# A change to a kernel

A Trainium2 kernel in raw Bass. Each change is traced through the code before it is run; then its result is given, and at the end why.

## The inputs

The reference program's inputs, by name, type and shape:

~~~text
L0_attn_normalized_resid_pre: float32 [16, 512, 128]
L0_attn_Qs: float32 [16, 128, 64]
L0_attn_Qbs: float32 [16, 64]
L0_attn_Ks: float32 [16, 128, 64]
L0_attn_Kbs: float32 [16, 64]
L0_attn_Vs: float32 [16, 128, 64]
L0_attn_Vbs: float32 [16, 64]
L0_attn_O: float32 [16, 64, 128]
L0_attn_Ob: float32 [128]
L0_ffn_w_gate: float32 [352, 128]
L0_ffn_w_up: float32 [352, 128]
L0_ffn_w_down: float32 [128, 352]
~~~

## The kernel

This version passes the check below. Parts that the changes do not touch are left out, as marked.

~~~python
import concourse.bass as bass
from concourse import mybir
from contextlib import ExitStack
def preln_block_kernel(nc, x, wq, bq, wk, bk, wv, bv, wo, bo, w_gate, w_up, w_down, out):
    f32, f32r, i32 = mybir.dt.float32, mybir.dt.float32r, mybir.dt.int32
    bf16 = mybir.dt.bfloat16
    ALU, ACT, AX = mybir.AluOpType, mybir.ActivationFunctionType, mybir.AxisListType
    NB, SEQ, D = x.shape
    NH, _, DH = wq.shape
    NI = w_gate.shape[0]
# ... lines 11 to 17 stand in the diff
    EPS, MASKED = 1e-5, -1e30
    ROUND = 1.5 * 2 ** 22
    SHRINK = 1 - 2.0 ** -22
    EXPONENT = 0x7F800000
# ... lines 22 to 31 stand in the diff
    TURNS = NB // 2 - 1
    xv = x.rearrange("b (j p) d -> b p j d", p=P)
    ov = out.rearrange("b (j p) d -> (b j) p d", p=P)
    ctx = ExitStack()
    with ctx:
        def sb(name, shape, dt=f32):
            return ctx.enter_context(nc.sbuf_tensor(name, shape, dt))
        def sem(name):
            return ctx.enter_context(nc.semaphore(name))
        wq_in = sb("wq_in", [P, NH, DH])
        wk_in = sb("wk_in", [P, NH, DH])
# ... lines 43 to 51 left out
        ident = sb("ident", [P, P])
        diff = sb("diff", [P, P])
        unit0 = sb("unit0", [1, P])
        mask = sb("mask", [P, SEQ], bf16)
# ... lines 56 to 58 left out
        a_hi = sb("a_hi", [P, NH, P], f32r)
        a_lo = sb("a_lo", [P, NH, P], f32r)
        va_hi = sb("va_hi", [P, NH * DH], f32r)
        va_lo = sb("va_lo", [P, NH * DH], f32r)
        wgT = sb("wgT", [P, NI])
        wuT = sb("wuT", [P, NI])
        wdT = sb("wdT", [P, len(ICH), D])
        x_in = sb("x_in", [P, 2, NT, D])
        xstat = sb("xstat", [P, NT, 6])
        xmv = sb("xmv", [P, NT, 2])
        xvar = sb("xvar", [P, NT])
        xrstd = sb("xrstd", [P, NT])
# ... lines 71 to 85 stand in the diff
        fstat = sb("fstat", [P, 6])
        fmv = sb("fmv", [P, 2])
        fvar = sb("fvar", [P, 1])
        frstd = sb("frstd", [P, 1])
        fn = sb("fn", [P, D])
        xq = sb("xq", [P, D])
        xqT = sb("xqT", [P, P])
        th = sb("th", [P, NI])
        ha = sb("ha", [P, NI])
        hh = sb("hh", [P, NI])
        hq = sb("hq", [P, NI])
        hqT = sb("hqT", [P, len(ICH), P])
        y_out = sb("y_out", [P, 2, D])
        q_max = sb("q_max", [P, HBLK])
        q_scale = sb("q_scale", [P, HBLK])
        q_rec = sb("q_rec", [P, HBLK])
# ... lines 102 to 109 stand in the diff
        consts_set, diff_set = sem("consts_set"), sem("diff_set")
        dve_set = sem("dve_set")
        qk_done, qa_set, ka_set = sem("qk_done"), sem("qa_set"), sem("ka_set")
# ... lines 113 to 129 stand in the diff
        gate_done, tanh_done, gate_taken = sem("gate_done"), sem("tanh_done"), sem("gate_taken")
        up_done, h_done, hquant = sem("up_done"), sem("h_done"), sem("hquant")
        ht_done, ht_taken, down_done, y_done = sem("ht_done"), sem("ht_taken"), sem("down_done"), sem("y_done")
        stored = [sem("stored0"), sem("stored1")]
# ... lines 134 to 136 left out
            def due(self, lead, limit, every=1, phase=0):
                n = self.t + lead - phase
                if n % every:
                    return None
                k = n // every
                if self.turn is None and not 0 <= k < limit:
                    return None
                return k
# ... lines 145 to 148 left out
        def wait(eng, s, sm, k, every=1, each=1):
            if s.turn is None:
                if k > 0:
                    eng.wait_ge(sm, each * k)
            else:
                assert k > 0
                eng.wait_ge(sm, s.n(k, every, each))
        def wait_alone(eng, s, sm, k, every=1, each=1):
            wait(eng, s, sm, k, every, each)
            eng.sem_inc(passed, 1)
        def walk(eng, do):
            for t in range(-LOAD, 0):
                do(Slot(t))
            with eng.Fori(0, TURNS) as turn:
                for t in range(PERIOD):
                    do(Slot(t, turn))
            for t in range(TURNS * PERIOD, HEADS):
                do(Slot(t))
        def ring_users(s):
            users = []
# ... lines 169 to 198 stand in the diff
        passes = -len(first_turn) % RING
        users_seen, ring_at = [], {}
        for t in [*PRO, *range(PERIOD), *range(TURNS * PERIOD, HEADS)]:
            for user in ring_users(Slot(t, 0 if 0 <= t < PERIOD else None)):
                ring_at[t, user[0]] = len(users_seen)
# ... lines 204 to 214 stand in the diff
                at -= RING
            if at < 0:
                return
            t, (_, k, sm, every) = users_seen[at]
            if s.turn is None and 0 <= t < PERIOD:
                k += (TURNS - 1) * PERIOD // every
            wait(nc.tensor, s, sm, k + 1, every)
        in_turn = len(first_turn) + passes
        begin = ring_at[0, "S0"]
        for n in range(1, 2 * RING + 1):
# ... lines 225 to 228 left out
        def _(sp):
            sp.sem_inc(stored[0], 16)
            sp.sem_inc(stored[1], 16)
            for dst, src in ((wq_in, wq), (wk_in, wk), (wv_in, wv)):
                sp.dma_start(dst[:, :, :], src.rearrange("h d k -> d h k")).then_inc(ld_w, 16)
            for dst, src in ((bq_row, bq), (bk_row, bk), (bv_row, bv)):
                sp.dma_start(dst[:, :], src.rearrange("(o h) k -> o (h k)", o=1)).then_inc(ld_w, 16)
            sp.dma_start(wo_sb[:, :, :], wo.rearrange("(p a) k d -> (a k) p d", a=2)).then_inc(ld_w, 16)
            sp.dma_start(bo_col[:, :], bo.rearrange("(d o) -> d o", o=1)).then_inc(ld_w, 16)
            for dst, src in ((wg_in, w_gate), (wu_in, w_up)):
                for c, (a, m) in enumerate(ICH):
                    sp.dma_start(dst[0:m, c, :], src[a:a + m, :]).then_inc(ld_f, 16)
            sp.dma_start(wd_in[:, :], w_down).then_inc(ld_f, 16)
            def do(s):
                b = s.due(LOAD, NB, NH)
# ... lines 244 to 257 stand in the diff
                    wait_alone(sp, s, y_done, f + 1, 4)
                    sp.dma_start(dst, y_out[:, f % 2, :]).then_inc(stored[f % 2], 16)
            walk(sp, do)
            sp.wait_ge(stored[0], 16 * (TILES // 2 + 1))
            sp.wait_ge(stored[1], 16 * (TILES // 2 + 1))
        @block.gpsimd
        def _(pool):
            nc.gpsimd.memset(ident[:, :], 1.0)
            nc.gpsimd.memset(half_pow[:, :], -0.5)
            nc.gpsimd.memset(unit0[:, :], 0.0)
            nc.gpsimd.memset(mask[:, :], 0.0)
            pool.drain()
            nc.gpsimd.memset(unit0[0:1, 0:1], 1.0)
            nc.gpsimd.affine_select(ident[:, :], ident[:, :], pattern=[[-1, P]], compare_op=ALU.is_equal,
                                    fill=0.0, base=0, channel_multiplier=1)
            nc.gpsimd.affine_select(mask[:, SEQ - P:SEQ], mask[:, SEQ - P:SEQ], pattern=[[-1, P]],
                                    compare_op=ALU.is_ge, fill=MASKED, base=0, channel_multiplier=1)
            pool.drain()
            nc.gpsimd.tensor_copy(diff[:, :], ident[:, :])
            pool.drain()
            nc.gpsimd.memset(diff[0:1, :], -1.0)
            pool.drain()
            nc.gpsimd.memset(diff[:, 0:1], 0.0)
# ... lines 281 to 287 stand in the diff
                    wait_alone(pool, s, x_stats, b + 1, NH)
                    nc.gpsimd.tensor_scalar(xvar[:, :], xmv[:, :, 1], EPS, None, ALU.add)
                    pool.drain()
                    nc.gpsimd.tensor_tensor(xrstd[:, :], xvar[:, :], half_pow[:, :], ALU.pow).then_inc(x_rstd, 1)
                if f is not None:
                    wait_alone(pool, s, f_stats, f + 1, 4)
                    nc.gpsimd.tensor_scalar(fvar[:, :], fmv[:, 1:2], EPS, None, ALU.add)
# ... lines 295 to 307 stand in the diff
            for p in range(NPAIR + 1):
                if p < NPAIR:
                    act.wait_ge(qk_done, p + 1)
                    if p >= 2:
                        act.wait_ge(am_done, p - 1)
                    nc.scalar.activation(qa[:, p % 2, :], qk_bank[p % 2][:, 0:P], ACT.Copy,
                                         scale=DH ** -0.5).then_inc(qa_set, 1)
                if p >= 1:
                    act.wait_ge(am_done, p)
                    for a in range(2):
                        last = nc.scalar.activation(a_hi[:, 2 * p - 2 + a, :], am_bank[(p - 1) % 2][a][:, 0:P],
                                                    ACT.Copy)
                    last.then_inc(ahi_set, 1)
            for n in range(2):
                act.wait_ge(vw_done, n + 1)
                nc.scalar.activation(va_hi[:, 512 * n:512 * n + 512], qk_bank[n][:, :],
# ... lines 324 to 339 stand in the diff
                        nc.scalar.activation(dst[:, :], bank_of(s, kind)[:, 0:NI], ACT.Copy).then_inc(wt_taken, 1)
                    act.wait_ge(wt_done, 3)
# ... lines 342 to 396 stand in the diff
                    nc.scalar.activation(attnT[:, :], acc[:, :], ACT.Identity,
                                         bias=bo_col[:, 0:1]).then_inc(attn_taken, 1)
            walk(act, do)
        @block.vector
        def _(dve):
            def blocks(ap):
                return ap.rearrange("p (n k) -> p n k", k=BLK)
            def over_block(ap, m, nb):
                return ap.rearrange("p (n o) -> p n o", o=1).to_broadcast([m, nb, BLK])
            def fp4_scale(src, m, nb):
                nc.vector.tensor_reduce(q_max[0:m, 0:nb], blocks(src), AX.X, ALU.max, apply_absolute_value=True)
                dve.drain()
                nc.vector.tensor_scalar(q_scale[0:m, 0:nb], q_max[0:m, 0:nb], 1.0 / 6.0, 1e-12, ALU.mult, ALU.max)
                dve.drain()
                nc.vector.reciprocal(q_rec[0:m, 0:nb], q_scale[0:m, 0:nb])
                dve.drain()
            def fp4_units(src, m, nb):
# ... lines 414 to 417 left out
                dve.drain()
                nc.vector.tensor_scalar(e.bitcast(i32), y.bitcast(i32), EXPONENT, None, ALU.bitwise_and)
                dve.drain()
                nc.vector.tensor_scalar(e, e, 1.0, None, ALU.max)
                dve.drain()
            def fp4_round(dst, m, nb):
                n = nb * BLK
                y, e = q_y[0:m, 0:n], q_e[0:m, 0:n]
                nc.vector.scalar_tensor_tensor(y, e, ROUND, y, ALU.mult, ALU.add)
                dve.drain()
                nc.vector.scalar_tensor_tensor(y, e, -ROUND, y, ALU.mult, ALU.add)
# ... lines 429 to 437 stand in the diff
                    if p >= 2:
                        dve.wait_ge(am_done, p - 1)
                    nc.vector.tensor_copy(ka[:, p % 2, :], qk_bank[p % 2][:, P:2 * P]).then_inc(ka_set, 1)
                if p >= 1:
                    dve.wait_ge(ahi_set, p)
                    for a in range(2):
                        last = nc.vector.tensor_tensor(a_lo[:, 2 * p - 2 + a, :], am_bank[(p - 1) % 2][a][:, 0:P],
                                                       a_hi[:, 2 * p - 2 + a, :].bitcast(f32), ALU.subtract)
                    last.then_inc(alo_set, 1)
# ... lines 447 to 451 left out
            pieces = [(m, w[0:m, c, :], XBLK) for w in (wg_in, wu_in) for c, (a, m) in enumerate(ICH)]
            pieces.append((P, wd_in[:, :], HBLK))
            def do(s):
                if s.turn is None and 0 <= s.t - WQUANT < len(pieces):
                    m, w, nb = pieces[s.t - WQUANT]
                    dve.wait_ge(ld_f, 16 * len(pieces))
                    dve.drain()
# ... lines 459 to 492 stand in the diff
                    nc.vector.tensor_tensor(x1[:, b % 2, :, :], bank_of(s, "fin")[:, :].rearrange("p (j d) -> p j d", d=D),
                                            x_in[:, b % 2, :, :], ALU.add).then_inc(x1_done, 1)
                f = s.due(FDOWN, TILES, 4)
                if f is not None:
                    wait(dve, s, down_done, f + 1, 4)
# ... lines 498 to 503 stand in the diff
                    fp4_units(fn[:, :], P, XBLK)
                if f1 is not None:
                    wait(dve, s, h_done, f1 + 1, 4)
                    fp4_scale(hh[:, :], P, HBLK)
                if f2 is not None:
                    wait(dve, s, ht_done, f2, 4)
                    fp4_round(hq[:, :], P, HBLK).then_inc(hquant, 1)
# ... lines 511 to 517 stand in the diff
                    wait(dve, s, xhi_done, b + 1, NH)
                    nc.vector.tensor_tensor(x_lo[:, b % 2, :], bank_of(s, "xT")[:, :], x_hi[:, b % 2, :].bitcast(f32),
                                            ALU.subtract).then_inc(xlo_done, 1)
                row_max(2)
                f = s.due(FUP, TILES, 4)
                if f is not None:
                    wait(dve, s, tanh_done, f + 1, 4)
                    nc.vector.scalar_tensor_tensor(ha[:, :], th[:, :], 1.0, bank_of(s, "gate")[:, 0:NI], ALU.add,
                                                   ALU.mult).then_inc(gate_taken, 1)
                    wait(dve, s, gate_taken, f + 1, 4)
                    wait(dve, s, up_done, f + 1, 4)
                    nc.vector.scalar_tensor_tensor(hh[:, :], ha[:, :], 0.5, bank_of(s, "up")[:, 0:NI], ALU.mult,
# ... lines 530 to 536 stand in the diff
                    for j in range(NT):
                        last = nc.vector.bn_aggr(xmv[:, j, :], xstat[:, j, :])
                    last.then_inc(x_stats, 1)
                b = s.due(XNORM, NB, NH)
                if b is not None:
                    wait(dve, s, x_rstd, b + 1, NH)
                    wait(dve, s, xt_done, b, NH)
                    for j in range(NT):
                        last = nc.vector.tensor_scalar(xn[:, j, 1:D], x_in[:, b % 2, j, 1:D], xmv[:, j, 0:1],
                                                       xrstd[:, j:j + 1], ALU.subtract, ALU.mult)
                    last.then_inc(x_normed, 1)
                fs = s.due(FSCALE, TILES, 4)
                if fs is not None:
# ... lines 550 to 552 left out
                    dve.drain()
                    fp4_scale(fn[:, :], P, XBLK)
                if fq is not None:
                    wait(dve, s, xqt_done, fq, 4)
                    fp4_round(xq[:, :], P, XBLK).then_inc(f_quant, 1)
# ... lines 558 to 560 left out
                if f is not None:
                    if f % NT == 0:
                        wait(dve, s, x1_done, f // NT + 1, NH)
                    nc.vector.bn_stats(fstat[:, :], x1[:, f // NT % 2, f % NT, :])
                    dve.drain()
# ... lines 566 to 568 left out
        def _(pe):
            def split3(dst, st, mv):
                nc.tensor.matmul(dst, st[0], mv[0], start=True, stop=False)
                nc.tensor.matmul(dst, st[0], mv[1], start=False, stop=False)
                return nc.tensor.matmul(dst, st[1], mv[0], start=False, stop=True)
            pe.wait_ge(ld_w, 16 * 8)
            pe.wait_ge(consts_set, 1)
            for p in range(NPAIR + 1):
                if p < NPAIR:
# ... lines 578 to 580 left out
                    for w, row, at in ((wq_in, bq_row, 0), (wk_in, bk_row, P)):
                        nc.tensor.matmul(qk_bank[p % 2][:, at:at + P], w[:, 2 * p:2 * p + 2, :], diff[:, :],
                                         start=True, stop=False)
                        last = nc.tensor.matmul(qk_bank[p % 2][:, at:at + P], row[0:1, P * p:P * p + P],
                                                unit0[0:1, :], start=False, stop=True)
                    last.then_inc(qk_done, 1)
                if p >= 1:
# ... lines 588 to 591 left out
                    for a in range(2):
                        last = nc.tensor.matmul(am_bank[(p - 1) % 2][a][:, 0:P],
                                                qa[DH * a:DH * a + DH, (p - 1) % 2, :],
                                                ka[DH * a:DH * a + DH, (p - 1) % 2, :], start=True, stop=True)
                    last.then_inc(am_done, 1)
# ... lines 597 to 600 left out
                                 start=False, stop=True).then_inc(vw_done, 1)
            pe.wait_ge(alo_set, NPAIR)
# ... lines 603 to 653 stand in the diff
                        wait_bank_free(s, kind)
                        for c, (a, m) in enumerate(ICH):
                            last = nc.tensor.transpose(bank_of(s, kind)[:, a:a + m], w[0:m, c, :], ident[0:m, 0:m])
                        last.then_inc(wt_done, 1)
                    wait_bank_free(s, "wd")
                    for c, (a, m) in enumerate(ICH):
# ... lines 660 to 683 stand in the diff
                    wait_bank_free(s, "down")
                    for c, (a, m) in enumerate(ICH):
# ... lines 686 to 698 stand in the diff
                    wait_bank_free(s, "xT")
                    for j in range(NT):
                        last = nc.tensor.transpose(bank_of(s, "xT")[:, P * j:P * j + P], xn[:, j, :], ident[:, :])
                    last.then_inc(xt_done, 1)
                vc = s.due(VPROJ, NB * NH)
                if vc is not None and vc % NH < 2 * NT:
                    vb, c = vc // NH, vc % NH
                    j, n = c // 2, c % 2
                    if c == 0:
                        wait(pe, s, xlo_done, vb + 1, NH)
# ... lines 709 to 740 stand in the diff
                    if p % NPAIR == 0:
# ... lines 742 to 747 stand in the diff
def kernel(**inputs):
    import numpy as _np
# ... lines 750 to 754 left out
    for name in _INS:
        a = _np.ascontiguousarray(inputs[name])
        arrays[f"in_{name}"] = a
        args.append(nc.dram_tensor(f"in_{name}", a.shape, _mybir.dt.from_np(a.dtype), kind="ExternalInput").ap())
# ... lines 759 to 762 left out
~~~

## The check

Each version is built for the chip and then run in the instruction-level simulator with its race detector on. The run must end, and the outputs must be finite and agree with the reference within bounds. A version can fail by a data race, a semaphore race, a deadlock, NaN or inf, wrong values, a read of memory that it has not written, or a refusal by the build. The simulator fills memory that was never written with NaN and refuses most reads of bytes that still belong to an earlier tile.

## Change 1, to the kernel above

~~~diff
--- before.py
+++ after.py
@@ -11,7 +11,7 @@
     P = 128
     NT = SEQ // P
     NPAIR = NH // 2
-    HEADS, PAIRS, GROUPS, TILES = NB * NH, NB * NPAIR, NB * NH // 4, NB * NT
+    HEADS, PAIRS, TILES = NB * NH, NB * NPAIR, NB * NT
     ICH = [(a, min(P, NI - a)) for a in range(0, NI, P)]
     BLK = 16
     XBLK, HBLK = D // BLK, NI // BLK
@@ -22,10 +22,12 @@
     S_CHUNKS = [[(3, 0, 512)], [(2, 0, 384), (0, 384, 128)], [(1, 0, 256)]]
     T_CHUNKS = [[(0, 0, 512)], [(1, 0, 384), (3, 384, 128)], [(2, 0, 256)]]
     CHUNK_AT, CHUNK_LEN = [0, 512, 1024], [512, 512, 256]
-    P_AT = {j: CHUNK_AT[c] + o for c, ch in enumerate(T_CHUNKS) for j, o, _ in ch}
+    S_AT = {i: CHUNK_AT[c] + o for c, ch in enumerate(S_CHUNKS) for i, o, _ in ch}
+    T_AT = {j: CHUNK_AT[c] + o for c, ch in enumerate(T_CHUNKS) for j, o, _ in ch}
     PLEN = sum(CHUNK_LEN)
-    FIN, OPROJ, ZT, PV, SCORE, MAXT, MAXS, PROJ = 22, 23, 24, 25, 26, 30, 31, 33
-    VPROJ, XT, XNORM, XSTAT, LOAD = 34, 35, 36, 37, 39
+    POOL_TILES = [0, 1]
+    FIN, OPROJ, PVB, PVA, PT, NORM, EXP, SCORE, PROJ = 22, 24, 25, 26, 27, 28, 29, 30, 32
+    VPROJ, XT, XNORM, XSTAT, LOAD = 33, 34, 35, 36, 38
     FSTAT, FSCALE, FQUANT, FUP, FH1, FH2, FTR, FDOWN = 7, 6, 5, 4, 3, 2, 1, 0
     WQUANT, WT = -16, -8
     PERIOD = 2 * NH
@@ -71,15 +73,14 @@
         xn = sb("xn", [P, NT, D])
         x_hi = sb("x_hi", [P, 2, SEQ], f32r)
         x_lo = sb("x_lo", [P, 2, SEQ], f32r)
-        q_hi = sb("q_hi", [P, 8, SEQ], f32r)
-        q_lo = sb("q_lo", [P, 8, SEQ], f32r)
-        v1 = sb("v1", [P, 2, NT, NH, DH + 1])
-        rowmax = sb("rowmax", [P, 2, 4 * NT])
-        negmax = sb("negmax", [4 * NT, 2, P], f32r)
-        junk = sb("junk", [P, 2, NT, SEQ], bf16)
-        probs = sb("probs", [P, 2, PLEN])
-        rsum = sb("rsum", [P, NT])
-        zn = sb("zn", [P, 2, NT, 2 * DH])
+        q_hi = sb("q_hi", [P, 4, SEQ], f32r)
+        q_lo = sb("q_lo", [P, 4, SEQ], f32r)
+        v1 = sb("v1", [P, 2, NT, NH, DH])
+        sc = sb("sc", [P, 4, PLEN])
+        negmax = sb("negmax", [P, 4, NT])
+        rsum = sb("rsum", [P, 4, NT])
+        rinv = sb("rinv", [P, 4, NT])
+        pT = sb("pT", [P, 4, PLEN])
         zT = sb("zT", [P, 2, SEQ])
         attnT = sb("attnT", [P, SEQ])
         x1 = sb("x1", [P, 2, NT, D])
@@ -102,8 +103,8 @@
         q_y = sb("q_y", [P, NI])
         q_e = sb("q_e", [P, NI])
         bank = [ctx.enter_context(nc.psum_tensor(f"bank{i}", [P, 512], f32)) for i in range(8)]
-        RING = 7
-        acc = bank[7]
+        RING = 6
+        z_bank, acc = bank[6:8]
         qk_bank, am_bank = bank[0:2], [bank[2:4], bank[4:6]]
         passed = sem("passed")
         ld_w, ld_f = sem("ld_w"), sem("ld_f")
@@ -113,17 +114,18 @@
         am_done, ahi_set, alo_set = sem("am_done"), sem("ahi_set"), sem("alo_set")
         vw_done, vahi_set, valo_set = sem("vw_done"), sem("vahi_set"), sem("valo_set")
         wquant, wt_done, wt_taken = sem("wquant"), sem("wt_done"), sem("wt_taken")
-        x_loaded, x_stats, x_rstd, x_normed = sem("x_loaded"), sem("x_stats"), sem("x_rstd"), sem("x_normed")
+        x_loaded = [sem("x_loaded0"), sem("x_loaded1")]
+        x_stats, x_rstd, x_normed = sem("x_stats"), sem("x_rstd"), sem("x_normed")
         xt_done, xhi_done, xlo_done = sem("xt_done"), sem("xhi_done"), sem("xlo_done")
         v_done, v_taken = sem("v_done"), sem("v_taken")
         proj_done, qhi_done, qlo_done = sem("proj_done"), sem("qhi_done"), sem("qlo_done")
         s_done = [sem(f"s_done{c}") for c in range(3)]
         s_maxed = [sem(f"s_maxed{c}") for c in range(3)]
-        maxt_done, neg_done, neg_placed = sem("maxt_done"), sem("neg_done"), sem("neg_placed")
-        t_done = [sem(f"t_done{c}") for c in range(3)]
-        exp_done = [sem(f"exp_done{c}") for c in range(3)]
-        masked, pv_done, z_normed = sem("masked"), sem("pv_done"), sem("z_normed")
-        zt_done, zt_taken, o_done, attn_taken = sem("zt_done"), sem("zt_taken"), sem("o_done"), sem("attn_taken")
+        exp_done, r_done = sem("exp_done"), sem("r_done")
+        p_normed = [sem("p_normed_pool"), sem("p_normed_dve")]
+        pt_done = [sem(f"pt_done{c}") for c in range(3)]
+        pt_taken = [sem(f"pt_taken{c}") for c in range(3)]
+        z_done, zt_taken, o_done, attn_taken = sem("z_done"), sem("zt_taken"), sem("o_done"), sem("attn_taken")
         fin_done, x1_done = sem("fin_done"), sem("x1_done")
         f_stats, f_rstd, f_quant = sem("f_stats"), sem("f_rstd"), sem("f_quant")
         xqt_done, xqt_taken = sem("xqt_done"), sem("xqt_taken")
@@ -169,30 +171,27 @@
             def add(kind, k, sm, every=1):
                 if k is not None:
                     users.append((kind, k, sm, every))
-            hs, ht, fd = s.due(MAXS, HEADS), s.due(SCORE, HEADS), s.due(FUP, TILES, 4)
+            hs, hp, fd = s.due(SCORE, HEADS), s.due(PT, HEADS), s.due(FUP, TILES, 4)
             if s.t == WT:
                 for n, kind in enumerate(("wg", "wu", "wd")):
                     add(kind, n, wt_taken)
             add("S0", hs, s_maxed[0])
             add("fin", s.due(FIN, NB, NH, NH - 1), x1_done, NH)
-            add("T0", ht, exp_done[0])
-            add("xqT", fd, xqt_taken, 4)
+            add("P0", hp, pt_taken[0])
             add("hqT", s.due(FTR, TILES, 4), ht_taken, 4)
             add("down", s.due(FDOWN, TILES, 4), y_done, 4)
             add("S1", hs, s_maxed[1])
-            add("maxT", s.due(MAXT, GROUPS, 4, 3), neg_done, 4)
+            add("P1", hp, pt_taken[1])
+            add("proj", s.due(PROJ, HEADS), qlo_done)
             add("xT", s.due(XT, NB, NH), xlo_done, NH)
             vc = s.due(VPROJ, NB * NH)
             if vc is not None and vc % NH < 2 * NT:
                 add("v", vc // NH * 2 * NT + vc % NH, v_taken, 2)
-            add("proj", s.due(PROJ, HEADS), qlo_done)
-            add("T1", ht, exp_done[1])
             add("S2", hs, s_maxed[2])
+            add("xqT", fd, xqt_taken, 4)
             add("gate", fd, gate_taken, 4)
-            add("z", s.due(PV, HEADS), z_normed)
+            add("P2", hp, pt_taken[2])
             add("up", fd, h_done, 4)
-            add("T2", ht, exp_done[2])
-            add("zT", s.due(ZT, PAIRS, 2, 1), zt_taken, 2)
             return users
         PRO = range(-LOAD, 0)
         first_turn = [(t, user) for t in range(PERIOD) for user in ring_users(Slot(t, 0))]
@@ -204,11 +203,8 @@
                 users_seen.append((t, user))
             if t in range(4, 4 + 3 * passes, 3):
                 users_seen.append((t, None))
-        def bank_of(s, kind, before=0):
-            t = s.t - before
-            if s.t >= TURNS * PERIOD > t:
-                t -= (TURNS - 1) * PERIOD
-            return bank[ring_at[t, kind] % RING]
+        def bank_of(s, kind):
+            return bank[ring_at[s.t, kind] % RING]
         def wait_bank_free(s, kind):
             at = ring_at[s.t, kind] - RING
             while at >= 0 and users_seen[at][1] is None:
@@ -244,14 +240,7 @@
                 if b is not None:
                     src = xv[b] if s.turn is None else xv[s.n(b, NH) & (NB - 1)]
                     wait_alone(sp, s, x1_done, b - 1, NH)
-                    sp.dma_start(x_in[:, b % 2, :, :], src).then_inc(x_loaded, 16)
-                g = s.due(MAXT, GROUPS, 4, 3)
-                if g is not None:
-                    wait_alone(sp, s, neg_done, g + 1, 4)
-                    wait(sp, s, qlo_done, 4 * g + 4, 1)
-                    at = 4 * (g % 2)
-                    sp.dma_start(q_lo[0:1, at:at + 4, :].bitcast(f32),
-                                 negmax[:, g % 2, :].bitcast(f32)).then_inc(neg_placed, 16)
+                    sp.dma_start(x_in[:, b % 2, :, :], src).then_inc(x_loaded[b % 2], 16)
                 f = s.due(FDOWN, TILES, 4)
                 if f is not None:
                     dst = ov[f] if s.turn is None else ov[s.n(f, 4)]
@@ -281,7 +270,7 @@
             pool.drain()
             pool.sem_inc(consts_set, 1)
             def do(s):
-                h = s.due(SCORE, HEADS)
+                h = s.due(NORM, HEADS)
                 b = s.due(XSTAT, NB, NH)
                 f = s.due(FSTAT, TILES, 4)
                 if b is not None:
@@ -295,13 +284,11 @@
                     pool.drain()
                     nc.gpsimd.tensor_tensor(frstd[:, :], fvar[:, :], half_pow[:, 0:1], ALU.pow).then_inc(f_rstd, 1)
                 if h is not None:
-                    for c, chunk in enumerate(T_CHUNKS):
-                        wait_alone(pool, s, exp_done[c], h + 1)
-                        for j, _, _ in chunk:
-                            blk = probs[:, h % 2, P_AT[j]:P_AT[j] + P]
-                            last = nc.gpsimd.affine_select(blk, blk, pattern=[[1, P]], compare_op=ALU.is_ge,
-                                                           fill=0.0, base=0, channel_multiplier=-1)
-                    last.then_inc(masked, 1)
+                    wait_alone(pool, s, r_done, h + 1)
+                    for i in POOL_TILES:
+                        p = sc[:, h % 4, S_AT[i]:S_AT[i] + P * (i + 1)]
+                        last = nc.gpsimd.tensor_scalar(p, p, rinv[:, h % 4, i:i + 1], None, ALU.mult)
+                    last.then_inc(p_normed[0], 1)
             walk(pool, do)
         @block.scalar
         def _(act):
@@ -324,16 +311,26 @@
                                      ACT.Copy).then_inc(vahi_set, 1)
             def do(s):
                 fd, ft = s.due(FUP, TILES, 4), s.due(FTR, TILES, 4)
-                h = s.due(SCORE, HEADS)
+                he, ht = s.due(EXP, HEADS), s.due(PT, HEADS)
                 def exp(c):
-                    if h is None:
+                    if he is None:
                         return
-                    wait(act, s, t_done[c], h + 1)
+                    wait(act, s, s_maxed[c], he + 1)
+                    for i, _, m in S_CHUNKS[c]:
+                        p = sc[:, he % 4, S_AT[i]:S_AT[i] + m]
+                        last = nc.scalar.activation(p, p, ACT.Exp, scale=-1.0, bias=negmax[:, he % 4, i:i + 1],
+                                                    accum_out=rsum[:, he % 4, i:i + 1])
+                    if c == 2:
+                        last.then_inc(exp_done, 1)
+                def take_probs(c):
+                    if ht is None:
+                        return
                     if c == 0:
-                        wait(act, s, pv_done, h - 1)
+                        wait(act, s, z_done, ht // 2 - 1, 2)
+                    wait(act, s, pt_done[c], ht + 1)
                     at, m = CHUNK_AT[c], CHUNK_LEN[c]
-                    nc.scalar.activation(probs[:, h % 2, at:at + m], bank_of(s, f"T{c}")[:, 0:m],
-                                         ACT.Exp).then_inc(exp_done[c], 1)
+                    nc.scalar.activation(pT[:, ht % 4, at:at + m], bank_of(s, f"P{c}")[:, 0:m],
+                                         ACT.Copy).then_inc(pt_taken[c], 1)
                 if s.t == WT:
                     for n, (kind, dst) in enumerate((("wg", wgT), ("wu", wuT))):
                         act.wait_ge(wt_done, n + 1)
@@ -342,55 +339,53 @@
                     for c, (a, m) in enumerate(ICH):
                         last = nc.scalar.activation(wdT[0:m, c, :], bank_of(s, "wd")[0:m, P * c:P * c + P], ACT.Copy)
                     last.then_inc(wt_taken, 1)
-                b = s.due(OPROJ, NB, NH, NH - 1)
-                if fd is not None:
-                    wait(act, s, xqt_done, fd + 1, 4)
-                    wait(act, s, up_done, fd, 4)
-                    nc.scalar.activation(xqT[:, :], bank_of(s, "xqT")[:, 0:P], ACT.Copy).then_inc(xqt_taken, 1)
+                take_probs(0)
                 if ft is not None:
                     wait(act, s, ht_done, ft + 1, 4)
                     wait(act, s, down_done, ft, 4)
                     nc.scalar.activation(hqT[:, 0:2, :], bank_of(s, "hqT")[:, 0:2 * P], ACT.Copy)
                     m = ICH[2][1]
-                    nc.scalar.activation(hqT[0:m, 2, :], bank_of(s, "hqT")[0:m, 2 * P:3 * P], ACT.Copy).then_inc(ht_taken, 1)
+                    nc.scalar.activation(hqT[0:m, 2, :], bank_of(s, "hqT")[0:m, 2 * P:3 * P],
+                                         ACT.Copy).then_inc(ht_taken, 1)
                 exp(0)
-                g = s.due(MAXT, GROUPS, 4, 3)
-                if g is not None:
-                    wait(act, s, maxt_done, g + 1, 4)
-                    wait(act, s, neg_placed, g - 1, 4, 16)
-                    nc.scalar.activation(negmax[:, g % 2, :], bank_of(s, "maxT")[0:4 * NT, 0:P], ACT.Copy,
-                                         scale=-1.0).then_inc(neg_done, 1)
+                take_probs(1)
+                hp = s.due(PROJ, HEADS)
+                if hp is not None:
+                    wait(act, s, proj_done, hp + 1)
+                    wait(act, s, s_done[2], hp - 3)
+                    nc.scalar.activation(q_hi[:, hp % 4, :], bank_of(s, "proj")[:, :], ACT.Copy).then_inc(qhi_done, 1)
                 xb = s.due(XT, NB, NH)
                 if xb is not None:
                     wait(act, s, xt_done, xb + 1, NH)
-                    wait(act, s, t_done[2], NH * (xb - 1))
+                    wait(act, s, s_done[2], NH * (xb - 1))
                     nc.scalar.activation(x_hi[:, xb % 2, :], bank_of(s, "xT")[:, :], ACT.Copy).then_inc(xhi_done, 1)
                 vc = s.due(VPROJ, NB * NH)
                 if vc is not None and vc % NH < 2 * NT:
                     vb, c = vc // NH, vc % NH
                     wait(act, s, v_done, 2 * NT * vb + c + 1, 2)
                     if c == 0:
-                        wait(act, s, pv_done, NH * (vb - 1))
+                        wait(act, s, z_done, NPAIR * (vb - 1), 2)
                     j, n = c // 2, c % 2
-                    nc.scalar.activation(v1[:, vb % 2, j, NH // 2 * n:NH // 2 * (n + 1), 0:DH],
+                    nc.scalar.activation(v1[:, vb % 2, j, NH // 2 * n:NH // 2 * (n + 1), :],
                                          bank_of(s, "v")[:, :].rearrange("p (h k) -> p h k", k=DH),
                                          ACT.Copy).then_inc(v_taken, 1)
-                hp = s.due(PROJ, HEADS)
-                if hp is not None:
-                    wait(act, s, proj_done, hp + 1)
-                    wait(act, s, t_done[2], hp - 7)
-                    nc.scalar.activation(q_hi[:, hp % 8, :], bank_of(s, "proj")[:, :], ACT.Copy).then_inc(qhi_done, 1)
                 exp(1)
+                p = s.due(PVB, PAIRS, 2, 1)
+                if p is not None:
+                    wait(act, s, z_done, p + 1, 2)
+                    wait(act, s, o_done, p - 1, 2)
+                    nc.scalar.activation(zT[:, p % 2, :], z_bank[:, :], ACT.Copy).then_inc(zt_taken, 1)
                 if fd is not None:
+                    wait(act, s, xqt_done, fd + 1, 4)
+                    wait(act, s, up_done, fd, 4)
+                    nc.scalar.activation(xqT[:, :], bank_of(s, "xqT")[:, 0:P], ACT.Copy).then_inc(xqt_taken, 1)
                     wait(act, s, gate_done, fd + 1, 4)
                     wait(act, s, gate_taken, fd, 4)
-                    nc.scalar.activation(th[:, :], bank_of(s, "gate")[:, 0:NI], ACT.Tanh, scale=0.5).then_inc(tanh_done, 1)
+                    nc.scalar.activation(th[:, :], bank_of(s, "gate")[:, 0:NI], ACT.Tanh,
+                                         scale=0.5).then_inc(tanh_done, 1)
+                take_probs(2)
                 exp(2)
-                p = s.due(ZT, PAIRS, 2, 1)
-                if p is not None:
-                    wait(act, s, zt_done, p + 1, 2)
-                    wait(act, s, o_done, p - 1, 2)
-                    nc.scalar.activation(zT[:, p % 2, :], bank_of(s, "zT")[:, :], ACT.Copy).then_inc(zt_taken, 1)
+                b = s.due(OPROJ, NB, NH, NH - 1)
                 if b is not None:
                     wait(act, s, o_done, NPAIR * (b + 1), 2)
                     wait(act, s, fin_done, b, NH)
@@ -429,9 +424,7 @@
                 dve.drain()
                 return nc.vector.tensor_tensor(blocks(dst), blocks(y), over_block(q_scale[0:m, 0:nb], m, nb),
                                                ALU.mult)
-            nc.vector.memset(xn[:, :, 0:1], 1.0)
-            nc.vector.memset(v1[:, 0, :, :, DH:DH + 1], 1.0)
-            nc.vector.memset(v1[:, 1, :, :, DH:DH + 1], 1.0).then_inc(dve_set, 1)
+            nc.vector.memset(xn[:, :, 0:1], 1.0).then_inc(dve_set, 1)
             for p in range(NPAIR + 1):
                 if p < NPAIR:
                     dve.wait_ge(qa_set, p + 1)
@@ -459,34 +452,23 @@
                     fp4_scale(w, m, nb)
                     fp4_units(w, m, nb)
                     fp4_round(w, m, nb).then_inc(wquant, 1)
-                h = s.due(MAXS, HEADS)
+                hr, h = s.due(NORM, HEADS), s.due(SCORE, HEADS)
+                if hr is not None:
+                    wait(dve, s, exp_done, hr + 1)
+                    nc.vector.reciprocal(rinv[:, hr % 4, :], rsum[:, hr % 4, :]).then_inc(r_done, 1)
                 def row_max(c):
                     if h is None:
                         return
-                    g = h // 4
-                    if c == 0 and h % 4 == 0:
-                        wait(dve, s, maxt_done, g - 1, 4)
+                    if c == 0:
+                        wait(dve, s, pt_done[2], h - 3)
                     wait_alone(dve, s, s_done[c], h + 1)
                     for i, at, m in S_CHUNKS[c]:
-                        col = NT * (h % 4) + i
                         last = nc.vector.tensor_tensor_reduce(
-                            out=junk[:, h % 2, i, 0:m], in0=bank_of(s, f"S{c}")[:, at:at + m],
-                            in1=mask[:, SEQ - m:SEQ], scale=1.0, scalar=-3e38, op0=ALU.add, op1=ALU.max,
-                            accum_out=rowmax[:, g % 2, col:col + 1])
+                            out=sc[:, h % 4, S_AT[i]:S_AT[i] + m], in0=bank_of(s, f"S{c}")[:, at:at + m],
+                            in1=mask[:, SEQ - m:SEQ], scale=-1.0, scalar=3e38, op0=ALU.add, op1=ALU.min,
+                            accum_out=negmax[:, h % 4, i:i + 1])
                     last.then_inc(s_maxed[c], 1)
                 row_max(0)
-                hz = s.due(ZT, HEADS)
-                if hz is not None:
-                    wait(dve, s, pv_done, hz + 1)
-                    if hz % 2 == 0:
-                        wait(dve, s, zt_done, hz // 2 - 1, 2)
-                    z = bank_of(s, "z", PV - ZT)[:, 0:NT * (DH + 1)].rearrange("p (j k) -> p j k", k=DH + 1)
-                    nc.vector.reciprocal(rsum[:, :], z[:, :, DH])
-                    dve.drain()
-                    at = DH * (hz % 2)
-                    nc.vector.tensor_tensor(zn[:, hz // 2 % 2, :, at:at + DH], z[:, :, 0:DH],
-                                            rsum[:, :].rearrange("p (j o) -> p j o", o=1).to_broadcast([P, NT, DH]),
-                                            ALU.mult).then_inc(z_normed, 1)
                 b = s.due(FIN, NB, NH, NH - 1)
                 if b is not None:
                     wait(dve, s, fin_done, b + 1, NH)
@@ -498,6 +480,13 @@
                     wait(dve, s, stored[f % 2], f // 2 + 1, 8, 16)
                     nc.vector.tensor_tensor(y_out[:, f % 2, :], bank_of(s, "down")[:, 0:D], x1[:, f // NT % 2, f % NT, :],
                                             ALU.add).then_inc(y_done, 1)
+                if hr is not None:
+                    wait(dve, s, r_done, hr + 1)
+                    for i in range(NT):
+                        if i not in POOL_TILES:
+                            p = sc[:, hr % 4, S_AT[i]:S_AT[i] + P * (i + 1)]
+                            last = nc.vector.tensor_scalar(p, p, rinv[:, hr % 4, i:i + 1], None, ALU.mult)
+                    last.then_inc(p_normed[1], 1)
                 row_max(1)
                 fq, f1, f2 = s.due(FQUANT, TILES, 4), s.due(FH1, TILES, 4), s.due(FH2, TILES, 4)
                 if fq is not None:
@@ -511,7 +500,7 @@
                 hp = s.due(PROJ, HEADS)
                 if hp is not None:
                     wait(dve, s, qhi_done, hp + 1)
-                    nc.vector.tensor_tensor(q_lo[:, hp % 8, :], bank_of(s, "proj")[:, :], q_hi[:, hp % 8, :].bitcast(f32),
+                    nc.vector.tensor_tensor(q_lo[:, hp % 4, :], bank_of(s, "proj")[:, :], q_hi[:, hp % 4, :].bitcast(f32),
                                             ALU.subtract).then_inc(qlo_done, 1)
                 b = s.due(XT, NB, NH)
                 if b is not None:
@@ -530,7 +519,7 @@
                                                    ALU.mult).then_inc(h_done, 1)
                 b = s.due(XSTAT, NB, NH)
                 if b is not None:
-                    wait(dve, s, x_loaded, b + 1, NH, 16)
+                    wait(dve, s, x_loaded[b % 2], b // 2 + 1, 2 * NH, 16)
                     for j in range(NT):
                         nc.vector.bn_stats(xstat[:, j, :], x_in[:, b % 2, j, :])
                     dve.drain()
@@ -603,51 +592,42 @@
             pe.wait_ge(valo_set, 2)
             pe.wait_ge(dve_set, 1)
             def do(s):
-                hs, ht, hp, hv = (s.due(n, HEADS) for n in (MAXS, SCORE, PROJ, PV))
-                def max_scores(c):
+                hs, ht, hp = s.due(SCORE, HEADS), s.due(PT, HEADS), s.due(PROJ, HEADS)
+                fd, ft, fy = s.due(FUP, TILES, 4), s.due(FTR, TILES, 4), s.due(FDOWN, TILES, 4)
+                def scores(c):
                     if hs is None:
                         return
-                    b = hs // NH % 2
                     if c == 0:
-                        wait(pe, s, qhi_done, hs + 1)
+                        wait(pe, s, qlo_done, hs + 1)
                     wait_bank_free(s, f"S{c}")
                     for i, at, m in S_CHUNKS[c]:
-                        last = nc.tensor.matmul(bank_of(s, f"S{c}")[:, at:at + m],
-                                                q_hi[:, hs % 8, P * i:P * i + P], x_hi[:, b, 0:m],
-                                                start=True, stop=True)
+                        last = split3(bank_of(s, f"S{c}")[:, at:at + m],
+                                      [v[:, hs % 4, P * i:P * i + P] for v in (q_hi, q_lo)],
+                                      [v[:, hs // NH % 2, 0:m] for v in (x_hi, x_lo)])
                     last.then_inc(s_done[c], 1)
-                def scores(c):
+                def turn_probs(c):
                     if ht is None:
                         return
-                    b = ht // NH % 2
                     if c == 0:
-                        wait(pe, s, qlo_done, ht + 1)
-                        if ht % 4 == 0:
-                            wait(pe, s, neg_placed, ht // 4 + 1, 4, 16)
-                    wait_bank_free(s, f"T{c}")
-                    for j, at, m in T_CHUNKS[c]:
-                        last = split3(bank_of(s, f"T{c}")[:, at:at + m],
-                                      [v[:, b, P * j:P * j + P] for v in (x_hi, x_lo)],
-                                      [v[:, ht % 8, P * j:SEQ] for v in (q_hi, q_lo)])
-                    last.then_inc(t_done[c], 1)
-                def values(tiles):
-                    if hv is None:
-                        return
-                    b = hv // NH % 2
-                    if tiles[0] == 0:
-                        wait(pe, s, masked, hv + 1)
-                        wait_bank_free(s, "z")
-                        if hv % NH == 0:
-                            wait(pe, s, v_taken, 2 * NT * (hv // NH + 1), 2)
-                    for i in tiles:
-                        for j in range(i + 1):
-                            at = P_AT[j] + P * (i - j)
-                            last = nc.tensor.matmul(bank_of(s, "z")[:, (DH + 1) * i:(DH + 1) * (i + 1)],
-                                                    probs[:, hv % 2, at:at + P], v1[:, b, j, hv % NH, :],
-                                                    start=(j == 0), stop=(j == i))
-                    if tiles[-1] == NT - 1:
-                        last.then_inc(pv_done, 1)
-                fd, ft, fy = s.due(FUP, TILES, 4), s.due(FTR, TILES, 4), s.due(FDOWN, TILES, 4)
+                        wait(pe, s, p_normed[0], ht + 1)
+                        wait(pe, s, p_normed[1], ht + 1)
+                    wait_bank_free(s, f"P{c}")
+                    for j, at, _ in T_CHUNKS[c]:
+                        for i in range(j, NT):
+                            dst = at + P * (i - j)
+                            src = S_AT[i] + P * j
+                            last = nc.tensor.transpose(bank_of(s, f"P{c}")[:, dst:dst + P],
+                                                       sc[:, ht % 4, src:src + P], ident[:, :])
+                    last.then_inc(pt_done[c], 1)
+                def values(p, tiles):
+                    for j in tiles:
+                        for a in range(2):
+                            h = 2 * p + a
+                            last = nc.tensor.matmul(z_bank[DH * a:DH * a + DH, P * j:SEQ],
+                                                    v1[:, h // NH % 2, j, h % NH, :],
+                                                    pT[:, h % 4, T_AT[j]:T_AT[j] + SEQ - P * j],
+                                                    start=(j == 0), stop=(j == NT - 1))
+                    return last
                 if s.t == WT:
                     pe.wait_ge(wquant, 2 * len(ICH) + 1)
                     for kind, w in (("wg", wg_in), ("wu", wu_in)):
@@ -660,24 +640,22 @@
                         last = nc.tensor.transpose(bank_of(s, "wd")[0:m, P * c:P * c + P], wd_in[:, a:a + m],
                                                    ident[:, :])
                     last.then_inc(wt_done, 1)
-                max_scores(0)
+                scores(0)
                 b = s.due(FIN, NB, NH, NH - 1)
                 if b is not None:
                     wait(pe, s, attn_taken, b + 1, NH)
                     wait_bank_free(s, "fin")
                     for j in range(NT):
-                        last = nc.tensor.transpose(bank_of(s, "fin")[:, P * j:P * j + P], attnT[:, P * j:P * j + P], ident[:, :])
+                        last = nc.tensor.transpose(bank_of(s, "fin")[:, P * j:P * j + P], attnT[:, P * j:P * j + P],
+                                                   ident[:, :])
                     last.then_inc(fin_done, 1)
-                scores(0)
-                if fd is not None:
-                    wait(pe, s, f_quant, fd + 1, 4)
-                    wait_bank_free(s, "xqT")
-                    nc.tensor.transpose(bank_of(s, "xqT")[:, 0:P], xq[:, :], ident[:, :]).then_inc(xqt_done, 1)
+                turn_probs(0)
                 if ft is not None:
                     wait(pe, s, hquant, ft + 1, 4)
                     wait_bank_free(s, "hqT")
                     for c, (a, m) in enumerate(ICH):
-                        last = nc.tensor.transpose(bank_of(s, "hqT")[0:m, P * c:P * c + P], hq[:, a:a + m], ident[:, :])
+                        last = nc.tensor.transpose(bank_of(s, "hqT")[0:m, P * c:P * c + P], hq[:, a:a + m],
+                                                   ident[:, :])
                     last.then_inc(ht_done, 1)
                 if fy is not None:
                     wait(pe, s, ht_taken, fy + 1, 4)
@@ -686,13 +664,15 @@
                         last = nc.tensor.matmul(bank_of(s, "down")[:, 0:D], hqT[0:m, c, :], wdT[0:m, c, :],
                                                 start=(c == 0), stop=(c == len(ICH) - 1))
                     last.then_inc(down_done, 1)
-                max_scores(1)
-                g = s.due(MAXT, GROUPS, 4, 3)
-                if g is not None:
-                    wait(pe, s, s_maxed[1], 4 * g + 4)
-                    wait(pe, s, s_maxed[2], 4 * g + 4)
-                    wait_bank_free(s, "maxT")
-                    nc.tensor.transpose(bank_of(s, "maxT")[0:4 * NT, 0:P], rowmax[:, g % 2, :], ident[:, :]).then_inc(maxt_done, 1)
+                scores(1)
+                turn_probs(1)
+                if hp is not None:
+                    hb = hp // NH
+                    if hp % NH == 0:
+                        wait(pe, s, xlo_done, hb + 1, NH)
+                    wait_bank_free(s, "proj")
+                    split3(bank_of(s, "proj")[:, :], [v[:, hp % NH, :] for v in (a_hi, a_lo)],
+                           [v[:, hb % 2, :] for v in (x_hi, x_lo)]).then_inc(proj_done, 1)
                 b = s.due(XT, NB, NH)
                 if b is not None:
                     wait(pe, s, x_normed, b + 1, NH)
@@ -709,32 +689,14 @@
                     wait_bank_free(s, "v")
                     split3(bank_of(s, "v")[:, :], [v[:, vb % 2, P * j:P * j + P] for v in (x_hi, x_lo)],
                            [v[:, 512 * n:512 * n + 512] for v in (va_hi, va_lo)]).then_inc(v_done, 1)
-                if hp is not None:
-                    hb = hp // NH
-                    if hp % NH == 0:
-                        wait(pe, s, xlo_done, hb + 1, NH)
-                    wait_bank_free(s, "proj")
-                    split3(bank_of(s, "proj")[:, :], [v[:, hp % NH, :] for v in (a_hi, a_lo)],
-                           [v[:, hb % 2, :] for v in (x_hi, x_lo)]).then_inc(proj_done, 1)
-                scores(1)
-                max_scores(2)
+                p = s.due(PVB, PAIRS, 2, 1)
+                if p is not None:
+                    values(p, range(1, NT)).then_inc(z_done, 1)
+                scores(2)
                 if fd is not None:
-                    wait(pe, s, xqt_taken, fd + 1, 4)
-                    wait_bank_free(s, "gate")
-                    nc.tensor.matmul(bank_of(s, "gate")[:, 0:NI], xqT[:, :], wgT[:, :], start=True, stop=True).then_inc(gate_done, 1)
-                values([0, 1, 2])
-                if fd is not None:
-                    wait_bank_free(s, "up")
-                    nc.tensor.matmul(bank_of(s, "up")[:, 0:NI], xqT[:, :], wuT[:, :], start=True, stop=True).then_inc(up_done, 1)
-                scores(2)
-                values([3])
-                p = s.due(ZT, PAIRS, 2, 1)
-                if p is not None:
-                    wait(pe, s, z_normed, 2 * p + 2)
-                    wait_bank_free(s, "zT")
-                    for j in range(NT):
-                        last = nc.tensor.transpose(bank_of(s, "zT")[:, P * j:P * j + P], zn[:, p % 2, j, :], ident[:, :])
-                    last.then_inc(zt_done, 1)
+                    wait(pe, s, f_quant, fd + 1, 4)
+                    wait_bank_free(s, "xqT")
+                    nc.tensor.transpose(bank_of(s, "xqT")[:, 0:P], xq[:, :], ident[:, :]).then_inc(xqt_done, 1)
                 p = s.due(OPROJ, PAIRS, 2, 1)
                 if p is not None:
                     wait(pe, s, zt_taken, p + 1, 2)
@@ -742,6 +704,23 @@
                         wait(pe, s, attn_taken, p // NPAIR, NH)
                     nc.tensor.matmul(acc[:, :], wo_sb[:, p % NPAIR, :], zT[:, p % 2, :], start=(p % NPAIR == 0),
                                      stop=(p % NPAIR == NPAIR - 1)).then_inc(o_done, 1)
+                if fd is not None:
+                    wait(pe, s, xqt_taken, fd + 1, 4)
+                    wait_bank_free(s, "gate")
+                    nc.tensor.matmul(bank_of(s, "gate")[:, 0:NI], xqT[:, :], wgT[:, :], start=True,
+                                     stop=True).then_inc(gate_done, 1)
+                turn_probs(2)
+                if fd is not None:
+                    wait_bank_free(s, "up")
+                    nc.tensor.matmul(bank_of(s, "up")[:, 0:NI], xqT[:, :], wuT[:, :], start=True,
+                                     stop=True).then_inc(up_done, 1)
+                p = s.due(PVA, PAIRS, 2, 1)
+                if p is not None:
+                    wait(pe, s, pt_taken[2], 2 * p + 2)
+                    wait(pe, s, zt_taken, p, 2)
+                    if p % NPAIR == 0:
+                        wait(pe, s, v_taken, 2 * NT * (p // NPAIR + 1), 2)
+                    values(p, [0])
             walk(pe, do)
 _INS = ['L0_attn_normalized_resid_pre', 'L0_attn_Qs', 'L0_attn_Qbs', 'L0_attn_Ks', 'L0_attn_Kbs', 'L0_attn_Vs',
         'L0_attn_Vbs', 'L0_attn_O', 'L0_attn_Ob', 'L0_ffn_w_gate', 'L0_ffn_w_up', 'L0_ffn_w_down']
~~~

### Trace

1. Hunks, in order.
 - `GROUPS` is dropped. `P_AT` splits into `S_AT` (3:0, 2:512, 0:896, 1:1024) and `T_AT` (0:0, 1:512, 3:896, 2:1024). The leads change.
 - `q_hi`/`q_lo` go from 8 slots to 4, and `v1` loses its ones column. `junk`, `probs`, `zn` and `rowmax` go. `sc`, `pT`, `rinv` come in; `negmax` and `rsum` are reshaped.
 - `RING` becomes 6; `z_bank` is bank 6 and `acc` bank 7.
 - Semaphores: `x_loaded` becomes a pair; `exp_done`, `r_done`, `p_normed`, `pt_done`, `pt_taken`, `z_done` are set up; `t_done`, `masked`, `pv_done`, `neg_*` go.
 - `ring_users` is reordered, and `bank_of` loses `before`.
 - SP loses the negmax DMA. Pool now normalizes tiles 0 and 1. ACT does exp in place, `take_probs` and `zT`. DVE does the reciprocal, the negated minimum and tiles 2 and 3. PE does `scores`, `turn_probs` and `values`.

2. Sizes. `take NH // 2 * DH = 512` with `2 * DH = P`: DH=64, NH=16, NPAIR=8, SEQ=512, NT=4, PLEN=1280, PERIOD=32. Per partition, removed: q 16384, v1 512, rowmax 128, old negmax 1024, junk 8192, probs 10240, rsum 16, zn 4096, total 40592. Added: sc 20480, pT 20480, three small ones 192, total 41152. Growth is 560 bytes; the full total cannot be formed.

3. Timetable. Head h is scored at slot h-30, exponentiated at h-29, normalized at h-28, transposed at h-27. Pair p runs `values(p, [0])` at 2p-25, tiles 1..3 at 2p-24, and OPROJ at 2p-23. Head 2p+1 is transposed at 2p-26, so `pt_taken[2]` at `2 * p + 2` is met from an earlier slot.

4. Softmax values. With `scale=-1.0`, `op0=ALU.add`, `op1=ALU.min`, does the mask change sign wrongly? If the scale applies to the sum, sc = -(s+mask), masked entries are +1e30 and the minimum is -max. `ACT.Exp, scale=-1.0, bias=negmax` gives exp(s+mask-max), with masked entries 0. The old line used scale 1.0, so it does not show where the scale applies; the Trainium skill does not say. This is a residual risk.

5. Layout. For i=3, j=1, source is `S_AT[3] + 128` = 128..255. Destination in P1 is 0+128*2 = 256..383, landing at pT 768..895. `values` reads `T_AT[1]` = 512 for 384 columns; the i=3 part is at 768. This agrees. All ten blocks fill 512+512+256, so no pT byte is left unwritten.

6. sc ring of 4. Row_max for h waits `pt_done[2], h - 3`, so head h-4 has been transposed, at slot h-31, one slot before. Its transposes waited both `p_normed`, so exp, Pool and DVE accesses to that slot are all ordered before. The same chain covers `negmax`, `rsum` and `rinv`: exp(h) follows `s_maxed` of h, hence `r_done` of h-4.

7. Same-engine read after write. The skill's VectorE page warns that a `[P,1]` operand can be stale without a semaphore. `reciprocal(...).then_inc(r_done, 1)` is followed by `wait(dve, s, r_done, hr + 1)` before the multiplies. Pool also waits `r_done`, which follows `exp_done`. Pool operands are all SBUF. Pool and DVE tiles do not overlap. Closed.

8. pT reuse. `z_done, ht // 2 - 1` at head 4 waits for count 1, pair 0, whose heads used slots 0 and 1. Head 5 the same; head 6 waits 2. Pair ht//2-2 ends at slot 2(ht//2)-28, at or before the slot preceding ht-27. No cycle.

9. q slots. ACT waits `s_done[2], hp - 3`, so head hp-4 has been scored, at slot hp-34 against hp-32. `q_lo` follows `qhi_done`. Scores wait `qlo_done`. x_hi for batch xb waits `s_done[2], NH * (xb - 1)`, at slot 16xb-47 against 16xb-34. v slots 16b-33..16b-26 precede the first `values` at 16b-25.

10. z_bank. Heads a=0 and a=1 use partitions 0-63 and 64-127. Does one start clear the other's sum? The skill's PSUM page clears a bank only in the quadrants written, so the two starts are independent. Tile j=0 covers all 512 columns; later tiles add to subranges. Columns 0..383 never see `stop=True` on their own, but that page measures last_mm as without effect; the simulator's bookkeeping is not shown. `zt_taken, p` guards the next pair; zT is guarded by `o_done, p - 1`. zT partitions are (a k), as `wo_sb` expects.

11. Ring order. PE uses S0, fin, P0, hqT, down, S1, P1, proj, xT, v, S2, xqT, gate, P2, up: exactly the order of `ring_users`. Every consumer now reads in the slot of its producer, so dropping `before` is harmless.

12. Ring deadlock, full slot (t a multiple of 4, with v). S2 needs P0 free; xqT needs down; gate needs S1; P2 needs P1; up needs proj. In the next slot S0 needs v, P0 needs S2, S1 needs xqT, P1 needs gate, proj needs P2. ACT order is P0, exp0, P1, proj, xT, v, exp1, zT, xqT, tanh, P2, exp2; PE gives each of these before it needs it. In a plain slot of seven uses P2 needs S0. No cycle.

13. DVE and Pool order. Row_max(0) at slot t needs P2's transposes of slot t-1, and PE reaches those without DVE of slot t. Pool may wait `f_stats` at the end of slot t before normalizing; PE wants `p_normed[0]` only in slot t+1. No cycle.

14. x_loaded. Batches alternate semaphores; batch b waits `b // 2 + 1` with every 2*NH=32, which is one increment of 16 per turn. The load of b+2 waits `x1_done` of b, which follows the stats wait, so two loads cannot meet one wait.

15. Loop edges. Inside the loop `due` has no limit. The last turn's slot 26 loads b=NB; the source is masked by `& (NB - 1)`, and the buffer's earlier batch NB-2 is finished by `x1_done, b - 1`. Slot 31 projects v for batch NB into v1[0], guarded by `z_done, NPAIR * (vb - 1)`. The smallest loop waits stay positive: OPROJ's `fin_done, b` at t=7 is 1, `x1_done` at t=10 is 2.

16. Turn-wrap. `passes` pads the turn to a multiple of 6, at slots 4..16, away from the edges. Slots -1 and 31 hold the same kinds. The asserting lines 225 to 228 are left out.

17. Weighing. No unordered access or cycle appears. The riskiest new access is row_max overwriting `sc`, closed by `wait(dve, s, pt_done[2], h - 3)`. What remains is the scale order of the reduce and the unstopped columns of z_bank. The forecast is a pass.

Verdict before the run: it passes the check (chance of passing: 77 in 100).

### Result

The version passed the check.

## Why change 1 passed

A near version failed with a semaphore race:

~~~text
SemaphoreRace: DVE (I-2514) waits for semaphore $118 x_loaded >= 16, which can be met by SP (I-70) (incremented it to 16) and also by SP (I-72) (incremented it to 32): on hardware the wait may pass after either.
~~~

From that version to this one (the hunks that bear on the fault; 6 others are left out):

~~~diff
--- before.py
+++ after.py
@@ -114,5 +115,6 @@
         vw_done, vahi_set, valo_set = sem("vw_done"), sem("vahi_set"), sem("valo_set")
         wquant, wt_done, wt_taken = sem("wquant"), sem("wt_done"), sem("wt_taken")
-        x_loaded, x_stats, x_rstd, x_normed = sem("x_loaded"), sem("x_stats"), sem("x_rstd"), sem("x_normed")
+        x_loaded = [sem("x_loaded0"), sem("x_loaded1")]
+        x_stats, x_rstd, x_normed = sem("x_stats"), sem("x_rstd"), sem("x_normed")
         xt_done, xhi_done, xlo_done = sem("xt_done"), sem("xhi_done"), sem("xlo_done")
         v_done, v_taken = sem("v_done"), sem("v_taken")
@@ -238,5 +241,5 @@
                     src = xv[b] if s.turn is None else xv[s.n(b, NH) & (NB - 1)]
                     wait_alone(sp, s, x1_done, b - 1, NH)
-                    sp.dma_start(x_in[:, b % 2, :, :], src).then_inc(x_loaded, 16)
+                    sp.dma_start(x_in[:, b % 2, :, :], src).then_inc(x_loaded[b % 2], 16)
                 f = s.due(FDOWN, TILES, 4)
                 if f is not None:
@@ -510,5 +520,5 @@
                 b = s.due(XSTAT, NB, NH)
                 if b is not None:
-                    wait(dve, s, x_loaded, b + 1, NH, 16)
+                    wait(dve, s, x_loaded[b % 2], b // 2 + 1, 2 * NH, 16)
                     for j in range(NT):
                         nc.vector.bn_stats(xstat[:, j, :], x_in[:, b % 2, j, :])
~~~

The most fragile place was the loading of `x_in`. SP issues batch 0 at slot -38 and batch 1 at slot -22. For batch 1 `wait_alone(sp, s, x1_done, b - 1, NH)` has k = 0, so in the prologue it emits no wait. DVE's stats wait stands at slot -36, and nothing orders it, or the completion of the first load, before the second load.

The near version put both loads on one `x_loaded`. Its message says the wait for `x_loaded >= 16` can be met by I-70 (to 16) and by I-72 (to 32), likely the loads of batches 0 and 1. The passing version alternates `x_loaded[b % 2]` and waits `b // 2 + 1` with period `2 * NH`. Load b+2, the next on the same semaphore, first waits `x1_done` for batch b, which follows that batch's stats on DVE.

The earlier kernel passed with one semaphore because SP's `wait_alone(sp, s, neg_done, g + 1, 4)`, at slot -27, came before load 1 at slot -23 and depended on batch 0's stats. This change removes that block.

The rule comes from the message. The Trainium skill's DMA page supports it: completions of two in-flight DMAs sharing a semaphore can mix, so each in-flight slot needs its own.

The trace in hindsight. Step 14 decided it: alternating semaphores, with load b+2 held by `x1_done` of batch b. It did not name the removed `neg_done` wait that had protected the single semaphore.

Step 16 is false in "at slots 4..16". One turn has 284 ring users (224 from S, P and proj; 40 from the feed-forward kinds; 16 v, 2 xT, 2 fin), so `passes` is 4 and the pads fall at slots 4, 7, 10 and 13.

Step 16 also rests partly on left-out lines. Step 4's scale order was a guess; the pass settles, for the simulator, that the scale acts so that masked scores vanish. It also settles step 10's doubt about columns without a stop there; the scale order is not settled for the chip.

To carry over. When a change removes a block from a queue that issues DMAs, check whether a wait in it kept two loads on one semaphore from being in flight together; if so, and a wait takes only the earlier load's count and not the total of both, each in-flight buffer needs its own semaphore, or the later load needs another wait that orders it after the earlier one's completion.
